# A change to a kernel

A Trainium2 kernel in raw Bass. Each change is traced through the code before it is run; then its result is given, and at the end why.

## The inputs

From the reference program:

~~~python
kernel_name = 'mk_macaron_d2_jaxref_r8_98ced8'
~~~

The reference program's inputs, by name, type and shape:

~~~text
L0_attn_x: float32 [2, 1024, 128]
L0_attn_W_attn: float32 [128, 384]
L0_attn_b_attn: float32 [384]
L0_attn_W_proj: float32 [128, 128]
L0_attn_b_proj: float32 [128]
L0_ffn_gate_w: float32 [8, 128]
L0_ffn_gate_bias: float32 [8]
L0_ffn_w1: float32 [8, 256, 128]
L0_ffn_w2: float32 [8, 128, 256]
L0_ffn_w3: float32 [8, 256, 128]
L0_ffn_sw1: float32 [256, 128]
L0_ffn_sw2: float32 [128, 256]
L0_ffn_sw3: float32 [256, 128]
L1_attn_Wq: float32 [128, 128]
L1_attn_bq: float32 [128]
L1_attn_Wk: float32 [128, 128]
L1_attn_bk: float32 [128]
L1_attn_Wv: float32 [128, 128]
L1_attn_bv: float32 [128]
L1_attn_Wo: float32 [128, 128]
L1_attn_bo: float32 [128]
L1_attn_rel_bias: float32 [32, 16]
L1_attn_W1: float32 [128, 128]
L1_attn_b1: float32 [128]
L1_attn_W2: float32 [128, 128]
L1_attn_b2: float32 [128]
L1_ffn_attn_norm_w: float32 [128]
L1_ffn_ffn_norm_w: float32 [128]
L1_ffn_qkv_w: float32 [128, 1536]
L1_ffn_qkv_b: float32 [1536]
L1_ffn_proj_w: float32 [1024, 128]
L1_ffn_proj_b: float32 [128]
L1_ffn_attn_sink: float32 [16]
L1_ffn_gate_w: float32 [128, 32]
L1_ffn_gate_b: float32 [32]
L1_ffn_W_up: float32 [32, 128, 256]
L1_ffn_W_down: float32 [32, 128, 128]
~~~

## The kernel

This version passes the check below. Parts that the changes do not touch are left out, as marked.

~~~python
import numpy as np
import concourse.bass as bass
from concourse import mybir
from contextlib import ExitStack
F32 = mybir.dt.float32
F32R = mybir.dt.float32r
BF16 = mybir.dt.bfloat16
U32 = mybir.dt.uint32
ACT = mybir.ActivationFunctionType
ALU = mybir.AluOpType
AX = mybir.AxisListType.X
D = 128
B, L = 2, 1024
T = B * L
NC = 512
NCH = T // NC
# ... lines 17 to 19 left out
def chunk(n, width=NC):
    return slice(n * width, (n + 1) * width)
class Phase:
# ... lines 23 to 25 left out
    def __enter__(self):
        self.stack, self.semaphores = ExitStack(), []
        return self
    def __exit__(self, *what):
        self.stack.__exit__(*what)
# ... lines 31 to 36 left out
    def sb(self, name, shape, dt=F32):
        return self.stack.enter_context(self.nc.sbuf_tensor(f"{self.tag}_{name}", shape, dt))
    def ps(self, name, shape=(128, NC), dt=F32):
        return self.stack.enter_context(self.nc.psum_tensor(f"{self.tag}_{name}", list(shape), dt))
    def sem(self, name):
        self.semaphores.append(self.nc.alloc_semaphore(f"{self.tag}_{name}"))
        return self.semaphores[-1]
    def block(self):
        return self.stack.enter_context(self.nc.Block())
# ... lines 46 to 61 left out
        block = p.block()
        @block.sync
        def _(sp):
            for name in sbuf:
                if name in dram:
                    sp.dma_start(sbuf[name][:], dram[name]).then_inc(loaded, 16)
            sp.wait_ge(loaded, 16 * sum(name in dram for name in sbuf))
        @block.gpsimd
        def _(pool):
            pool.memset(sbuf["zero_bf"][:], 0.0).then_inc(zeroed, 1)
            pool.memset(sbuf["mean_w"][:], 1.0 / D).then_inc(zeroed, 1)
            pool.wait_ge(zeroed, 2)
def feature_norm(nc, tag, sbuf, src, dst, eps, center=True, weight=None, second=None,
                 early=None):
    with Phase(nc, tag) as p:
        mean = [p.ps(f"mean{n}") for n in range(3)] if center else None
        power = p.ps("power", [128, NT])
        spread = [p.ps(f"spread{n}") for n in range(NCH)]
# ... lines 80 to 95 left out
        block = p.block()
        x = dst if center else src
        per_chunk = NC // 128
        @block.sync
        def _(sp):
            if early is not None:
                early.load(sp)
        def lay(engine, n, columns, columns_done, into, done):
            engine.wait_ge(columns_done, 1)
            engine.tensor_tensor(
                into[:, chunk(n)].rearrange("p (t c) -> p t c", c=128),
                sbuf["ident"][:].unsqueeze(1).to_broadcast([128, per_chunk, 128]),
                columns[:, chunk(n, per_chunk)].unsqueeze(2).to_broadcast([128, per_chunk, 128]),
                ALU.mult).then_inc(done[n % 2], 1)
        @block.gpsimd
        def _(pool):
            pool.memset(eps_col[:], eps / D ** 2).then_inc(eps_set, 1)
            for n in range(1, NCH, 2):
                lay(pool, n, inv, inv_done, diagonal, diagonals)
            for n in range(1, NCH if second is not None else 0, 2):
                lay(pool, n, inv2, inv2_done, diagonal2, diagonals2)
        @block.tensor
        def _(pe):
            if center:
                for n in range(NCH):
# ... lines 121 to 130 left out
            for n in range(NCH):
# ... lines 132 to 134 left out
            for n in range(NCH if second is not None else 0):
# ... lines 136 to 141 left out
        def _(act):
            for n in range(NCH):
                if center:
                    act.wait_ge(centered, n + 1)
                act.activation(square[:, chunk(n)], x[:, chunk(n)], ACT.Square).then_inc(squared, 1)
            act.wait_ge(eps_set, 1)
            act.wait_ge(power_done, 1)
            act.activation(dev[:], power[:], ACT.Sqrt, bias=eps_col[:, 0:1],
                           scale=1.0 / D ** 2).then_inc(dev_done, 1)
            if second is not None:
                act.wait_ge(column, 2)
                act.activation(dev[:], inv2[:], ACT.Sqrt, bias=eps_col[:, 0:1],
                               scale=1.0 / D ** 4).then_inc(dev2_done, 1)
        @block.vector
        def _(dve):
            if center:
                for n in range(NCH):
# ... lines 159 to 168 left out
            for n in range(0, NCH, 2):
                lay(dve, n, inv, inv_done, diagonal, diagonals)
            if second is not None:
# ... lines 172 to 176 left out
                for n in range(0, NCH, 2):
                    lay(dve, n, inv2, inv2_done, diagonal2, diagonals2)
            if center:
                dve.wait_ge(centered, NCH)
            for n in range(NCH):
# ... lines 182 to 197 left out
            dve.wait_ge(scaled, NCH)
def router(nc, tag, sbuf, h, cut_h, gate, bias, combine_dram, E, K, softmax_first):
    with Phase(nc, tag) as p:
        logits = p.ps("logits", [128, NT, E])
        turned = [p.ps(f"turned{n}") for n in range(NCH)]
# ... lines 203 to 214 left out
        block = p.block()
# ... lines 216 to 220 left out
        def _(pe):
            for t in range(NT):
                mm = pe.matmul(logits[:, t, :], h[:, chunk(t, 128)], gate[:, 0:E], start=True, stop=True)
            mm.then_inc(logits_done, 1)
            pe.wait_ge(combine_done, 1)
            for t in range(NT):
                mm = pe.transpose(turned[t // 4][0:E, chunk(t % 4, 128)], combine[:, t, :],
                                  sbuf["ident"][:])
                if t % 4 == 3:
                    mm.then_inc(turned_done, 1)
        @block.scalar
        def _(act):
            for n in range(NCH):
                act.activation(cut_h[0][:, chunk(n)], h[:, chunk(n)], ACT.Copy).then_inc(high_done, 1)
            act.wait_ge(shifted, 1)
            if softmax_first:
                act.activation(scores[:], biased[:], ACT.Exp).then_inc(exp_done, 1)
            else:
                act.activation(picked[:, :, 0:K], top[:, :, 0:K], ACT.Exp).then_inc(exp_done, 1)
            for n in range(NCH):
                act.wait_ge(turned_done, n + 1)
                act.activation(combine_T[:, chunk(n)], turned[n][0:E, :], ACT.Copy).then_inc(copied, 1)
# ... lines 243 to 290 left out
        def _(pool):
            pool.memset(ones[:], 1.0).then_inc(ones_set, 1)
            pool.wait_ge(ones_set, 1)
            for n in range(NCH):
                pool.wait_ge(high_done, n + 1)
                pool.tensor_tensor(cut_h[1][:, chunk(n)], h[:, chunk(n)], cut_h[0][:, chunk(n)],
                                   ALU.subtract).then_inc(low_done, 1)
            pool.wait_ge(low_done, NCH)
        @block.sync
        def _(sp):
            if softmax_first:
                sp.wait_ge(ones_set, 1)
                sp.dma_start(combine_dram[E:E + 1, :], ones[:]).then_inc(stored, 16)
            sp.wait_ge(copied, NCH)
            sp.dma_start(combine_dram[0:E, :], combine_T[:]).then_inc(stored, 16)
            sp.wait_ge(stored, 32 if softmax_first else 16)
def cut_parts(phase):
    return phase.sb("h_high", [128, T], F32R), phase.sb("h_low", [128, T], F32R)
def experts(nc, tag, sbuf, cut_h, x, weights, combine_dram, halves, routed, shared, inner=None):
    steps = NCH * halves
# ... lines 311 to 315 left out
    with Phase(nc, tag) as p:
        y = [p.ps(f"y{n}") for n in range(NCH)]
        gate_up = [p.ps(f"gate_up{s}", [128, 2, NC]) for s in range(2)]
# ... lines 319 to 326 left out
        gated = [p.sb(f"gated{s}", [128, NC]) for s in range(SLOTS)]
        hidden = [p.sb(f"hidden{s}", [128, NC]) for s in range(SLOTS)]
        high = [p.sb(f"high{s}", [128, NC], F32R) for s in range(SLOTS)]
        low = [p.sb(f"low{s}", [128, NC], F32R) for s in range(SLOTS)]
# ... lines 331 to 340 left out
        block = p.block()
# ... lines 342 to 405 left out
        def _(pe):
            pe.sem_inc(down_done, EXPERT_CREDIT)
            for n in range(NCH):
                pe.matmul(y[n][:], sbuf["zero_bf"][:, 0:128], sbuf["zero_bf"][:, :], start=True,
                          stop=False, skip_group_check=True)
            def up(it, j):
                slot, n, half = place(j % (2 * steps))
# ... lines 413 to 415 left out
                for which in range(2):
                    at = slice(half * 256 + which * 128, half * 256 + which * 128 + 128)
                    for part, (a, b) in enumerate([(w_high, h_high), (w_high, h_low), (w_low, h_high)]):
                        mm = pe.matmul(gate_up[j % 2][:, which, :], a[slot][:, at], b[:, chunk(n)],
                                       start=(part == 0), stop=(part == 2))
                mm.then_inc(gate_up_done, 1)
            def down(it, j):
                slot, n, half = place(j)
                if j % steps == 0:
                    pe.wait_ge(down_low_done, it * 2 + slot + 1 + 2)
                if j % BY_POOL == BY_POOL - 1:
                    pe.wait_ge(low_done[1], it * (2 * steps // BY_POOL) + (j + 1) // BY_POOL)
                else:
                    pe.wait_ge(low_done[0], it * (2 * steps - 2 * steps // BY_POOL) + j + 1 - j // BY_POOL)
                for a, b in [(down_high, high), (down_low, high), (down_high, low)]:
                    mm = pe.matmul(y[n][:], a[slot][:, chunk(half, 128)], b[j % SLOTS][:], start=False,
                                   stop=False, skip_group_check=True)
                mm.then_inc(down_done, 1)
            for j in range(LEAD):
                up(0, j)
            left = steps if shared else 2 * steps
            def step(it, j, following):
                if not (isinstance(it, int) and j + LEAD >= left):
                    up(it, j + LEAD)
                down(it, j)
            pair_steps(pe, step)
        @block.scalar
        def _(act):
            def silu(it, j):
                act.wait_ge(gate_up_done, it * (2 * steps) + j + 1)
                act.activation(gated[j % SLOTS][:], gate_up[j % 2][:, 0, :], ACT.Silu
                               ).then_inc(silu_done, 1)
            def cut_weights(loaded, k, slot):
                act.wait_ge(w_loaded[slot], loaded * 16)
                act.activation(w_high[slot][:], w[slot][:], ACT.Copy).then_inc(w_high_done, 1)
            def cut_down(loaded, k, slot):
                act.wait_ge(down_loaded[slot], loaded * 16)
                act.wait_ge(down_done, k * steps - steps + EXPERT_CREDIT)
                act.activation(down_high[slot][:], w_down[slot][:], ACT.Copy).then_inc(down_high_done, 1)
            def step(it, j, following):
                if not (isinstance(it, int) and j + 1 == left):
                    silu(it, j + 1)
                act.wait_ge(hidden_done, it * (2 * steps) + j + 1 + EXPERT_CREDIT)
                act.activation(high[j % SLOTS][:], hidden[j % SLOTS][:], ACT.Copy).then_inc(high_done, 1)
                at = (it + 1 + j // steps, following, (j // steps + 1) % 2)
                if following is not None and j % steps == CUT_AT:
                    cut_weights(*at)
                if following is not None and j % steps == CUT_DOWN_AT:
                    cut_down(*at)
            left = steps if shared else 2 * steps
            cut_weights(1, 0, 0)
            cut_down(1, 0, 0)
            silu(0, 0)
            pair_steps(act, step)
        @block.vector
        def _(dve):
            dve.sem_inc(product_done, STEP_CREDIT)
            dve.sem_inc(hidden_done, EXPERT_CREDIT)
            if inner is not None:
                dve.scalar_tensor_tensor(out=x[:], in0=inner[:], scalar=0.5, in1=x[:], op0=ALU.mult,
                                         op1=ALU.add).then_inc(inner_added, 1)
            def step(it, j, following):
                slot, n, half = place(j)
                s = j % SLOTS
                dve.wait_ge(silu_done, it * (2 * steps) + j + 1)
                dve.tensor_tensor(hidden[s][:], gate_up[j % 2][:, 1, :], gated[s][:],
                                  ALU.mult).then_inc(product_done, 1)
                if j % BY_POOL:
                    cut_hidden(dve, it, j - 1)
                if j % steps == 0:
                    dve.wait_ge(share_loaded[slot], it * 16 + 16)
                dve.wait_ge(product_done, it * (2 * steps) + j + 1 + STEP_CREDIT)
                dve.tensor_tensor(hidden[s][:], hidden[s][:], share[slot][:, chunk(n)],
                                  ALU.mult).then_inc(hidden_done, 1)
            pair_steps(dve, step)
            if inner is not None:
                dve.wait_ge(inner_added, 1)
            dve.wait_ge(down_done, total * steps + EXPERT_CREDIT)
            for n in range(NCH):
                dve.scalar_tensor_tensor(out=x[:, chunk(n)], in0=y[n][:], scalar=0.5,
                                         in1=x[:, chunk(n)], op0=ALU.mult,
                                         op1=ALU.add).then_inc(x_done, 1)
            dve.wait_ge(x_done, NCH)
HEADS, KV, DH = 16, 4, 64
# ... lines 500 to 506 stand in the diff
        v_acc = [p.ps(f"v_acc{s}", [128, KV * DH]) for s in range(2)]
        w, cos, sin = early["win_qkv_w"], early["win_cos"], early["win_sin"]
        bias, v_bias = early["win_qk_b"], early["win_v_b"]
        w_high = [p.sb(f"w_high{s}", [128, 256], F32R) for s in range(W_SLOTS)]
        w_low = [p.sb(f"w_low{s}", [128, 256], F32R) for s in range(W_SLOTS)]
        h_high, h_low = p.sb("h_high", [128, T], F32R), p.sb("h_low", [128, T], F32R)
# ... lines 513 to 518 stand in the diff
                                                 p.sem("rotated"))
        v_done, v_copied = p.sem("v_done"), p.sem("v_copied")
        block = p.block()
# ... lines 522 to 528 stand in the diff
            for t in range(NT):
                if t >= 2:
                    pe.wait_ge(v_copied, t - 1)
                pe.matmul(v_acc[t % 2][:], h[:, chunk(t, 128)], w[:, V_AT:], start=True,
                          stop=True).then_inc(v_done, 1)
            pe.wait_ge(h_low_done, NCH)
            for i, (m, n) in enumerate(items):
                if n == 0:
                    pe.wait_ge(w_low_done, m + 1)
                if i >= ROT:
                    pe.wait_ge(sin_done, i - ROT + 1)
                for which in range(2):
                    for part, (a, b) in enumerate([(w_high, h_high), (w_high, h_low), (w_low, h_high)]):
                        mm = pe.matmul(acc[i % ROT][:, which, :], a[m % W_SLOTS][:, chunk(which, 128)],
                                       b[:, chunk(n)], start=(part == 0), stop=(part == 2))
                mm.then_inc(acc_done, 1)
        @block.scalar
        def _(act):
            for n in range(NCH):
                act.activation(h_high[:, chunk(n)], h[:, chunk(n)], ACT.Copy).then_inc(h_high_done, 1)
            early.wait(act)
            for m in range(BLOCKS):
                if m >= W_SLOTS:
                    act.wait_ge(acc_done, (m - W_SLOTS + 1) * NCH)
                act.activation(w_high[m % W_SLOTS][:], w[:, chunk(m, 256)], ACT.Copy
                               ).then_inc(w_high_done, 1)
        @block.vector
        def _(dve):
            def cut(m):
                dve.wait_ge(w_high_done, m + 1)
                dve.tensor_tensor(w_low[m % W_SLOTS][:], w[:, chunk(m, 256)], w_high[m % W_SLOTS][:],
                                  ALU.subtract).then_inc(w_low_done, 1)
            for n in range(NCH):
                dve.wait_ge(h_high_done, n + 1)
                dve.tensor_tensor(h_low[:, chunk(n)], h[:, chunk(n)], h_high[:, chunk(n)],
                                  ALU.subtract).then_inc(h_low_done, 1)
            early.wait(dve)
            for t in range(NT):
                dve.wait_ge(v_done, t + 1)
                dve.tensor_tensor(v[:, t + 1, :], v_acc[t % 2][:], v_bias[:], ALU.add).then_inc(v_copied, 1)
                if t >= NT - W_SLOTS:
                    cut(t - (NT - W_SLOTS))
            for i, (m, n) in enumerate(items):
                if i >= 4:
                    dve.wait_ge(rotated, i - 3)
                dve.wait_ge(acc_done, i + 1)
                pairs = [(by_cos, cos, cos_done), (by_sin, sin, sin_done)]
                for which, (into, factor, done) in enumerate(pairs):
                    dve.scalar_tensor_tensor(out=into[i % 4][:], in0=acc[i % ROT][:, which, :],
                                             scalar=bias[:, which, m:m + 1], in1=factor[:, chunk(n % 2)],
                                             op0=ALU.add, op1=ALU.mult).then_inc(done, 1)
                if n == 1 and W_SLOTS <= m + W_SLOTS - 1 < BLOCKS:
                    cut(m + W_SLOTS - 1)
            dve.wait_ge(v_copied, NT)
        @block.gpsimd
        def _(pool):
            pool.memset(k[:, :, 0:128], 0.0).then_inc(zeroed, 1)
            pool.memset(v[:, 0, :], 0.0).then_inc(zeroed, 1)
            for i in range(len(items)):
                pool.wait_ge(cos_done, i + 1)
                pool.wait_ge(sin_done, i + 1)
                pool.tensor_tensor(target(i), by_cos[i % 4][:], by_sin[i % 4][:], ALU.add
                                   ).then_inc(rotated, 1)
            pool.wait_ge(rotated, len(items))
            pool.wait_ge(zeroed, 2)
HEAD_ORDER = [0, 2, 1, 3]
def window_attention(nc, tag, sbuf, dram, q, k, v, spare):
    UNITS = NT * KV
    scale = DH ** -0.5
    with Phase(nc, tag) as p:
        scores = [p.ps(f"scores{s}", [128, REP, 256]) for s in range(2)]
        turned = p.ps("turned", [128, 2, REP * 128])
        outs = [p.ps(f"outs{s}") for s in range(2)]
        mask = p.sb("mask", [128, 2, 256], BF16)
        mask_f = p.sb("mask_f", [128, 2, 256])
        ident_bf = p.sb("ident_bf", [128, 128], BF16)
        sink = p.sb("sink", [128, 2, HEADS])
        probs = [p.sb(f"probs{s}", [128, REP, 256])[:] for s in range(2)]
        probs += [spare[:, s * 1024:(s + 1) * 1024].rearrange("p (r c) -> p r c", r=REP) for s in range(2)]
        probs_T = [p.sb(f"probs_T{s}", [128, 2, REP * 128]) for s in range(4)]
# ... lines 609 to 619 left out
        block = p.block()
        @block.sync
        def _(sp):
            sp.dma_start(mask_f[:], dram["win_mask"]).then_inc(loaded, 16)
            sp.dma_start(sink[:, 0, :], dram["win_sink"]).then_inc(loaded, 16)
        @block.tensor
        def _(pe):
            pe.wait_ge(masked, 2)
            def score(u):
                t, j = u // KV, u % KV
# ... lines 630 to 652 left out
            def out(pair, kt):
# ... lines 654 to 659 left out
                for e in range(2):
                    mm = pe.matmul(outs[pair % 2][64 * e:64 * e + 64, :],
                                   v[:, t + kt, (j + e) * DH:(j + e + 1) * DH],
# ... lines 663 to 676 left out
        def _(dve):
# ... lines 678 to 686 left out
            def with_sink(u):
                j, s = u % KV, u % 4
# ... lines 689 to 692 left out
            def less_maximum(u):
                j, s = u % KV, u % 4
# ... lines 695 to 732 left out
        def _(act):
# ... lines 734 to 747 left out
            def copy_out(pair):
                t, half = pair // 2, pair % 2
                act.wait_ge(out_done, pair + 1)
                act.activation(q[:, 4 * half:4 * half + 4, chunk(t, 128)],
# ... lines 752 to 763 left out
def project(nc, tag, pieces, early, name, resid, out, load=False):
    count = len(pieces)
    with Phase(nc, tag) as p:
        acc = [p.ps(f"acc{n}") for n in range(NCH)]
        w, b = early[name + "_w"], early[name + "_b"]
        acc_done, added = p.sem("acc_done"), p.sem("added")
        block = p.block()
        @block.sync
        def _(sp):
            if load:
                early.load(sp)
        @block.tensor
        def _(pe):
            early.wait(pe)
            for n in range(NCH):
                for c in range(count):
                    mm = pe.matmul(acc[n][:], w[:, c, :], pieces[c][:, chunk(n)], start=(c == 0),
                                   stop=(c == count - 1))
                mm.then_inc(acc_done, 1)
        @block.vector
        def _(dve):
            early.wait(dve)
            for n in range(NCH):
                dve.wait_ge(acc_done, n + 1)
                dve.scalar_tensor_tensor(out=out[:, chunk(n)], in0=acc[n][:], scalar=b[:, 0:1],
                                         in1=resid[:, chunk(n)], op0=ALU.add,
                                         op1=ALU.add).then_inc(added, 1)
            dve.wait_ge(added, NCH)
def window_block(nc, tag, sbuf, dram, x, h):
    with Phase(nc, tag) as p:
        u = p.sb("u", [128, T])
        with Phase(nc, tag + "s") as inner:
            q = inner.sb("q", [128, 8, T])
            k = inner.sb("k", [128, KV, T + 128])
            v = inner.sb("v", [128, NT + 1, KV * DH])
# ... lines 799 to 818 left out
def transform(nc, tag, h, early, name, out):
    with Phase(nc, tag) as p:
# ... lines 821 to 823 left out
        block = p.block()
        @block.tensor
        def _(pe):
            early.wait(pe)
            for i in range(NCH):
                pe.matmul(acc[i][:], w[:, 0, :], h[:, chunk(i)], start=True, stop=True).then_inc(acc_done, 1)
        @block.scalar
        def _(act):
            early.wait(act)
            for i in range(NCH):
                act.wait_ge(acc_done, i + 1)
                act.activation(out[:, chunk(i)], acc[i][:], ACT.Identity, bias=b[:, 0:1]).then_inc(copied, 1)
class Narrow:
    def __init__(self, phase, dram, positions_split):
# ... lines 838 to 840 left out
        self.q_slot = [phase.sb(f"q_slot{s}", [128, 2, 4, NC], BF16) for s in range(3)]
# ... lines 842 to 858 left out
    def store_part(self, sp):
# ... lines 860 to 863 left out
        for half in range(2):
            dst = self.dram["q_parts"][i, :, half, :, :].rearrange("d n q -> n d q")
            if self.positions_split:
                self.stores += self.store(sp, dst, self.q_parts[64 * half:64 * half + 64, i, :], self.stored)
                continue
            for b in range(B):
                sp.dma_start(dst[b * NH:(b + 1) * NH, :, :],
                             self.q_parts[:, i, chunk(2 * b + half)]).then_inc(self.stored, 16)
# ... lines 872 to 887 left out
def qkv_in_parts(nc, tag, dram, narrow, h, early, name, v):
    ROT = 6
    positions_split = narrow.positions_split
    order = ([2] if v is not None else []) + [0, 1]
    VALUES = NCH if v is not None else 0
    items = [(m, n) for m in order for n in range(NCH)]
    with Phase(nc, tag) as p:
        acc = [p.ps(f"acc{s}") for s in range(ROT)]
        w, b = early[name + "_w"], early[name + "_b"]
        rest = [p.sb(f"rest{s}", [128, NC]) for s in range(ROT)]
# ... lines 898 to 900 left out
        block = p.block()
# ... lines 902 to 904 left out
        def _(sp):
            if v is not None:
                sp.wait_ge(v_done, VALUES)
                narrow.store(sp, dram["v_heads"][:, 0, :, :], v[:], narrow.v_stored)
            for m, i in narrow.unstored[:1 if positions_split else 2 * PARTS]:
                sp.wait_ge(cut[i], NCH * (m + 1))
                narrow.store_part(sp)
        @block.gpsimd
        def _(pool):
            narrow.prepare_values(pool)
            narrow.prepare_slots(pool, [0, 1])
            pool.wait_ge(narrow.set, narrow.sets)
        @block.tensor
        def _(pe):
            early.wait(pe)
            for i, (m, n) in enumerate(items):
                if i - ROT in range(VALUES):
                    pe.wait_ge(v_done, i - ROT + 1)
                elif i >= ROT:
                    pe.wait_ge(left[0], i - ROT - VALUES + 1)
                pe.matmul(acc[i % ROT][:], w[:, m, :], h[:, chunk(n)], start=True, stop=True
                          ).then_inc(acc_done, 1)
# ... lines 927 to 930 left out
        def _(act):
            early.wait(act)
            for i in range(len(items) + 2):
                if i < VALUES:
                    m, n = items[i]
                    act.wait_ge(acc_done, i + 1)
                    act.activation(v[:, chunk(n)], acc[i % ROT][:], ACT.Identity, bias=b[:, m:m + 1]
                                   ).then_inc(v_done, 1)
                for piece in range(PARTS):
                    if i - piece in pieces:
                        act.wait_ge(left[piece], i - piece - VALUES + 1)
                        act.activation(part(i - piece, piece), rest[(i - piece) % ROT][:], ACT.Copy
                                       ).then_inc(cut[piece], 1)
        @block.vector
        def _(dve):
            early.wait(dve)
            for i in range(VALUES, len(items) + PARTS - 1):
                if i < len(items):
                    if i - ROT in pieces:
                        dve.wait_ge(cut[PARTS - 1], i - ROT - VALUES + 1)
                    dve.wait_ge(acc_done, i + 1)
                    m = items[i][0]
                    dve.tensor_scalar(rest[i % ROT][:], acc[i % ROT][:], b[:, m:m + 1], None,
                                      ALU.add).then_inc(left[0], 1)
                for piece in range(1, PARTS):
                    k = i - piece
                    if k in pieces:
                        dve.wait_ge(cut[piece - 1], k - VALUES + 1)
                        dve.wait_ge(left[piece - 1], k - VALUES + 1)
                        dve.tensor_tensor(rest[k % ROT][:], rest[k % ROT][:], part(k, piece - 1),
                                          ALU.subtract).then_inc(left[piece], 1)
def narrow_attention(nc, tag, sbuf, dram, narrow, causal):
    scale = HD ** -0.5 if causal else 1.0
    granules = []
    for qh in range(2):
        for kt in range(GRANULE_TILES):
            lo = max(qh * NC, kt * 128) if causal else qh * NC
            if lo < (qh + 1) * NC:
                granules.append((qh, kt, lo, (qh + 1) * NC - lo))
    items = []
    for qh in range(2):
        for qt in range(4 * qh, 4 * qh + 4):
            for hh in range(4):
                keys = (qt + 1) * 128 if causal else L
                items += [("score", qt, hh, k0, min(NC, keys - k0)) for k0 in range(0, keys, NC)]
# ... lines 976 to 985 left out
    with Phase(nc, tag) as p:
        m_bank = [p.ps(f"m_bank{s}") for s in range(3)]
        e_bank = [p.ps(f"e_bank{s}", [128, 2, NC]) for s in range(2)]
# ... lines 989 to 991 left out
        probs = [p.sb(f"probs{s}", [128, 4, NC]) for s in range(2)]
        o_sb = [p.sb(f"o_sb{s}", [128, NC]) for s in range(2)]
# ... lines 994 to 1010 left out
        block = p.block()
# ... lines 1012 to 1103 left out
        def _(pe):
# ... lines 1105 to 1123 left out
            def scores(group, s, g, pair):
# ... lines 1125 to 1128 left out
                for a in range(2):
                    hh = 2 * pair + a
                    diagonal = causal and lo == kt * 128
                    mm = pe.matmul(e_bank[pair][:, a, 0:width], k_slot[s][:, hh, chunk(kt, 128)],
                                   q_slot[s][:, qh, hh, lo - qh * NC:], start=True, stop=not diagonal)
# ... lines 1134 to 1137 left out
            def values(group, s, g):
# ... lines 1139 to 1144 left out
                at = lo - qh * NC
# ... lines 1146 to 1173 left out
        def _(dve):
            dve.sem_inc(m_taken, 3)
            def m_item(group, s, m):
# ... lines 1177 to 1185 left out
                dve.tensor_reduce(maxima[:, k0 // NC, col:col + 1], bank[:, 0:width], AX,
# ... lines 1187 to 1239 left out
        block = p.block()
        heads = narrow.v_heads
        @block.gpsimd
        def _(pool):
            narrow.prepare_slots(pool, [2])
            pool.wait_ge(narrow.set, narrow.sets)
        @block.tensor
        def _(pe):
            early.wait(pe)
            for t in range(NT):
                if t >= 4:
                    pe.wait_ge(copied, t - 3)
                pe.matmul(acc[t % 4][:], h[:, chunk(t, 128)], w[:], start=True, stop=True
                          ).then_inc(acc_done, 1)
        @block.vector
        def _(dve):
            early.wait(dve)
            for t in range(NT):
                b_at, kt = t // GRANULE_TILES, t % GRANULE_TILES
                dve.wait_ge(acc_done, t + 1)
                dve.tensor_tensor(heads[:, 4 * b_at:4 * b_at + 4, kt, :, 0:HD],
                                  acc[t % 4][:].rearrange("p (g e d) -> p g e d", g=4, e=4),
                                  b[:].rearrange("p (g e d) -> p g e d", g=4, e=4),
                                  ALU.add).then_inc(copied, 1)
# ... lines 1264 to 1270 left out
        block = p.block()
# ... lines 1272 to 1294 left out
        def _(dve):
            dve.wait_ge(compact_loaded, 16)
            dve.reciprocal(compact[:], compact[:]).then_inc(inverted, 1)
            dve.wait_ge(loaded, 16 * count)
            dve.tensor_tensor(att[:], att[:], inverse[:], ALU.mult).then_inc(scaled, 1)
            dve.wait_ge(scaled, 1)
            if add is not None:
                dve.tensor_tensor(att[:], att[:], extra[:], ALU.add).then_inc(scaled, 1)
                dve.wait_ge(scaled, 2)
# ... lines 1304 to 1317 left out
def turn_values(nc, tag, sbuf, dram, narrow, v_true):
    width = 2 * SPAN + 2
    with Phase(nc, tag) as p:
# ... lines 1321 to 1325 left out
        table_acc = p.ps("table_acc", [NH, 2, NC])
# ... lines 1327 to 1331 left out
        block = p.block()
        heads = narrow.v_heads
        @block.sync
        def _(sp):
            sp.dma_start(hot[:], dram["bucket_hot"]).then_inc(table_loaded, 16)
            sp.dma_start(rel[:], dram["rel_bias"]).then_inc(table_loaded, 16)
            sp.wait_ge(narrow.v_stored, 16 * HD)
            for b in range(B):
                sp.dma_start(v[:, b, :], dram["v_heads"][b * NH:(b + 1) * NH, 0, :, :]).then_inc(loaded, 16)
            sp.wait_ge(table_copied, 2)
            sp.dma_start(dram["bias_table"], table[:]).then_inc(table_stored, 16)
            narrow.store_part(sp)
            sp.wait_ge(table_stored, 16)
        @block.gpsimd
        def _(pool):
            narrow.prepare_slots(pool, [2])
            pool.wait_ge(narrow.set, narrow.sets)
        @block.tensor
        def _(pe):
            pe.wait_ge(table_loaded, 32)
            pe.matmul(table_acc[:, 0, :], rel[:], hot[:, 0:NC], start=True, stop=True).then_inc(table_done, 1)
            pe.matmul(table_acc[:, 1, 0:width - NC], rel[:], hot[:, NC:width], start=True,
                      stop=True).then_inc(table_done, 1)
            pe.wait_ge(loaded, 16 * B)
            for t in range(2 * NT):
                if t == NT:
                    pe.wait_ge(sorted_, B)
                if t >= 4:
                    pe.wait_ge(copied, t - 3)
                src = v if t < NT else ordered
                pe.transpose(acc[t % 4][:], src[:, (t % NT) // 8, chunk(t % 8, 128)],
                             sbuf["ident"][:]).then_inc(done, 1)
        @block.scalar
        def _(act):
            act.wait_ge(table_done, 2)
            act.activation(table[:, 0:NC], table_acc[:, 0, :], ACT.Copy).then_inc(table_copied, 1)
            act.activation(table[:, NC:width], table_acc[:, 1, 0:width - NC], ACT.Copy).then_inc(table_copied, 1)
            act.wait_ge(loaded, 16 * B)
            for b in range(B):
                act.activation(ordered[:, b, :].rearrange("p (t c) -> p c t", c=NH),
                               v[:, b, :].rearrange("p (c t) -> p c t", c=NH), ACT.Copy
                               ).then_inc(sorted_, 1)
        @block.vector
        def _(dve):
            for t in range(2 * NT):
                b, kt = (t % NT) // 8, t % 8
                dve.wait_ge(done, t + 1)
                if t < NT:
                    dve.tensor_copy(heads[:, 4 * b:4 * b + 4, kt, :, 0:HD],
                                    acc[t % 4][:].rearrange("p (g e d) -> p g e d", g=4, e=4)
                                    ).then_inc(copied, 1)
                else:
                    dve.tensor_copy(v_true[:, b, kt, :], acc[t % 4][:]).then_inc(copied, 1)
# ... lines 1385 to 1390 left out
        after = p.sb("after", [128, B, 6, 128])
        before = p.sb("before", [128, B, 6, 128])
# ... lines 1393 to 1398 left out
        block = p.block()
# ... lines 1400 to 1402 left out
        def _(sp):
            sp.dma_start(flip[:], dram["flip"]).then_inc(loaded, 16)
            base = dram["bias_table"]
            for h in range(NH):
                if h >= 4:
                    sp.wait_ge(head_done, h - 3)
                src = bass.AP(tensor=base.tensor, offset=base.offset + h * width,
                              ap=[[1, 128], [1, 640]])
                sp.dma_start(window[h % 4][:], src).then_inc(window_loaded[h % 4], 16)
            sp.wait_ge(out_copied, NT)
            for b in range(B):
                sp.dma_start(dram["bias_out"][b * NH:(b + 1) * NH, :, :], out[:, chunk(b, L)]
                             ).then_inc(narrow.bias_stored, 16)
# ... lines 1416 to 1448 left out
        def _(pool):
            for i in range(6):
                for s, sums in enumerate((after, before)):
                    at = 5 - i if s == 0 else i
                    tile = at + 2 if s == 0 else at
                    if i == 0:
                        pool.tensor_copy(sums[:, :, at, :], v[:, :, tile, :]).then_inc(summed[s], 1)
                    else:
                        pool.wait_ge(summed[s], i)
                        pool.tensor_tensor(sums[:, :, at, :], sums[:, :, at + 1 if s == 0 else at - 1, :],
                                           v[:, :, tile, :], ALU.add).then_inc(summed[s], 1)
        @block.scalar
        def _(act):
            while narrow.unstored:
                narrow.store_part(act)
            for t in range(NT):
                b, qt = t // 8, t % 8
                act.wait_ge(turn_done, t + 1)
                act.activation(out[:, chunk(b, L)].rearrange("p (c t) -> p c t", c=NH)[:, :, chunk(qt, 8)],
                               turned[t % 2][:].rearrange("p (t c) -> p c t", c=NH),
                               ACT.Copy).then_inc(out_copied, 1)
        @block.vector
        def _(dve):
            for g in range(4):
                dve.wait_ge(head_done, 4 * g + 4)
                for b in range(B):
                    last = dve.tensor_copy(
                        mixed[:, b, :, chunk(g, 32)].rearrange("p t (e d) -> p e t d", e=4),
                        acc[g % 2][:, :, chunk(b, 64)].rearrange("p e (t d) -> p e t d", d=HD))
                last.then_inc(group_copied, 1)
# ... lines 1479 to 1481 left out
        block = p.block()
        @block.vector
        def _(dve):
            dve.tensor_tensor(x[:], x[:], y[:], ALU.add).then_inc(added, 1)
            dve.wait_ge(added, 1)
# ... lines 1487 to 1501 left out
        project(nc, tag + "z", [h], early, "enc_o", u, u)
        feature_norm(nc, tag + "f", sbuf, u, u, 0.0)
        transform(nc, tag + "h", u, early, "enc_1", h)
        project(nc, tag + "i", [h], early, "enc_2", u, u)
        feature_norm(nc, tag + "j", sbuf, u, u, 0.0)
        add_to(nc, tag + "k", x, u)
def mixture(nc, tag, sbuf, dram, x, h):
    feature_norm(nc, tag + "n", sbuf, x, h, EPS)
    with Phase(nc, tag) as p:
        cut_h = cut_parts(p)
        router(nc, tag + "r", sbuf, h, cut_h, sbuf["moe_gate"], sbuf["moe_bias"][:], dram["combine8"],
               8, 2, True)
        experts(nc, tag + "e", sbuf, cut_h, x, dram["moe_w"], dram["combine8"], halves=2, routed=8,
                shared=True)
def build(nc, dram, out):
    Phase.cleared = []
    with ExitStack() as stack:
        sbuf = {}
        for name, shape, dt in [
            ("x", [128, T], F32), ("ident", [128, 128], F32), ("mean_w", [128, 128], F32),
            ("zero_bf", [128, NC], BF16), ("iota", [128, 32], F32),
            ("moe_gate", [128, 8], F32), ("moe_bias", [128, 8], F32),
            ("win_norm", [128, 2], F32), ("win_gate", [128, 32], F32), ("win_gate_b", [128, 32], F32),
        ]:
            sbuf[name] = stack.enter_context(nc.sbuf_tensor(name, shape, dt))
        x = sbuf["x"]
        load_constants(nc, dram, sbuf)
        h = stack.enter_context(nc.sbuf_tensor("h", [128, T], F32))
        mixture(nc, "f1", sbuf, dram, x, h)
        causal_block(nc, "a1", sbuf, dram, x, h)
        mixture(nc, "f2", sbuf, dram, x, h)
        window_block(nc, "g1", sbuf, dram, x, h)
        encoder_block(nc, "b1", sbuf, dram, x, h)
        window_block(nc, "g2", sbuf, dram, x, h)
        with Phase(nc, "store") as p:
            stored = p.sem("stored")
            block = p.block()
            @block.sync
            def _(sp):
                sp.dma_start(out, x[:]).then_inc(stored, 16)
                sp.wait_ge(stored, 16)
def host_arrays(i):
    a = {}
    f = lambda v: np.ascontiguousarray(v, dtype=np.float32)
    a["x"] = f(np.asarray(i["L0_attn_x"]).reshape(T, D).T)
    a["ident"] = f(np.eye(128))
    a["iota"] = f(np.tile(np.arange(32), (128, 1)))
    a["moe_gate"] = f(np.asarray(i["L0_ffn_gate_w"]).T)
    a["moe_bias"] = f(np.tile(np.asarray(i["L0_ffn_gate_bias"]), (128, 1)))
    w1, w2, w3 = (np.concatenate([np.asarray(i[f"L0_ffn_w{k}"]), np.asarray(i[f"L0_ffn_sw{k}"])[None]])
                  for k in (1, 2, 3))
    packed = []
    for half in range(2):
        rows = slice(half * 128, half * 128 + 128)
        packed += [w1[:, rows, :].transpose(0, 2, 1), w3[:, rows, :].transpose(0, 2, 1)]
    for half in range(2):
        packed.append(w2[:, :, half * 128:half * 128 + 128].transpose(0, 2, 1))
    a["moe_w"] = f(np.concatenate(packed, axis=2))
    w, b = np.asarray(i["L0_attn_W_attn"]), np.asarray(i["L0_attn_b_attn"])
    a["attn_qk_w"] = f(w[:, :256].reshape(D, 2, D))
    a["attn_qk_b"] = f(b[:256].reshape(2, D).T)
    a["attn_v_w"], a["attn_v_b"] = f(w[:, 256:]), f(np.tile(b[256:], (128, 1)))
    a["attn_proj_w"] = f(np.asarray(i["L0_attn_W_proj"])[:, None, :])
    a["attn_proj_b"] = f(np.asarray(i["L0_attn_b_proj"])[:, None])
    r, c = np.arange(128)[:, None], np.arange(128)[None, :]
    a["causal_mask"] = f(np.stack([np.where(c <= r, 0.0, MASKED), np.where(c >= r, 0.0, MASKED)], 1))
    e = lambda name: np.asarray(i["L1_attn_" + name])
    a["enc_qkv_w"] = f(np.stack([e(n).T for n in ("Wq", "Wk", "Wv")], 1))
    a["enc_qkv_b"] = f(np.stack([e(n) for n in ("bq", "bk", "bv")], 1))
    for name, w, b in (("o", "Wo", "bo"), ("1", "W1", "b1"), ("2", "W2", "b2")):
        a[f"enc_{name}_w"], a[f"enc_{name}_b"] = f(e(w).T[:, None, :]), f(e(b)[:, None])
    a["rel_bias"] = f(e("rel_bias"))
    a["flip"] = f(np.eye(128)[::-1])
    apart = np.arange(2 * SPAN + 2) - SPAN
    n = np.abs(apart)
    exact = BUCKETS // 4
    large = exact + (np.log(np.maximum(n, 1).astype(np.float32) / exact) / np.log(128 / exact)
                     * (BUCKETS // 2 - exact)).astype(np.int32)
    bucket = (apart < 0) * (BUCKETS // 2) + np.where(n < exact, n, np.minimum(large, BUCKETS // 2 - 1))
    a["bucket_hot"] = f(bucket[None, :] == np.arange(BUCKETS)[:, None])
# ... lines 1582 to 1591 stand in the diff
    position = np.arange(L, dtype=np.float32) / np.float32(32.0)
    frequency = np.float32(1.0) / np.float32(150000.0) ** (np.arange(0, DH, 2, dtype=np.float32) / np.float32(DH))
    angle = (position[None, :] * frequency[:, None]).astype(np.float32)
    rows = np.tile(np.repeat(np.arange(DH // 2), 2), 2)
    sign = np.where(np.arange(128) % 2 == 0, -1.0, 1.0)[:, None]
    a["win_cos"], a["win_sin"] = f(np.cos(angle)[rows]), f(np.sin(angle)[rows] * sign)
    qi, ki = np.arange(128)[:, None], np.arange(128)[None, :]
    before, own = np.where(ki >= qi, 0.0, MASKED), np.where(ki <= qi, 0.0, MASKED)
    masks = np.stack([np.concatenate([before, own], 1), np.concatenate([np.full((128, 128), MASKED), own], 1)], 1)
    a["win_mask"] = f(masks)
    sink = g("attn_sink")
    a["win_sink"] = f(np.tile(sink.reshape(KV, REP)[:, HEAD_ORDER].reshape(-1), (128, 1)))
    a["win_norm"] = f(np.stack([g("attn_norm_w"), g("ffn_norm_w")], 1))
    proj = g("proj_w").reshape(2, 2, REP, DH, D)[:, :, HEAD_ORDER]
    a["win_proj_w"] = f(proj.transpose(1, 3, 0, 2, 4).reshape(128, 8, D))
    a["win_proj_b"] = f(g("proj_b")[:, None])
    a["win_gate"], a["win_gate_b"] = f(g("gate_w")), f(np.tile(g("gate_b"), (128, 1)))
    up = g("W_up")
    a["win_experts"] = f(np.concatenate([up[:, :, 128:], up[:, :, :128], g("W_down")], axis=2))
    return a
SCRATCH = {"combine8": ([9, T], F32), "combine32": ([32, T], F32),
           "q_parts": ([PARTS, HD, 2, B * NH, NC], BF16), "k_parts": ([B * NH, PARTS, HD, L], BF16),
           "v_heads": ([B * NH, 1, HD, L], F32), "bias_out": ([B * NH, HD, L], F32),
           "bias_table": ([NH, 2 * SPAN + 2], F32),
           "inverse_totals": ([B * NH, L], F32), "heads_out": ([B * NH, HD + 1, L], F32)}
def declare(nc, arrays):
    dram = {name: nc.dram_tensor(f"in_{name}", list(a.shape), mybir.dt.from_np(a.dtype),
                                 kind="ExternalInput").ap() for name, a in arrays.items()}
    for name, (shape, dt) in SCRATCH.items():
        dram[name] = nc.dram_tensor(f"scratch_{name}", shape, dt).ap()
    out = nc.dram_tensor("out_0", [D, T], F32, kind="ExternalOutput").ap()
    return dram, out
def kernel(**inputs):
    import concourse.bacc as bacc
    from concourse.bass_utils import run_bass_kernel_spmd as run
    arrays = host_arrays(inputs)
    nc = bacc.Bacc("TRN2", target_bir_lowering=False, num_devices=1)
    dram, out = declare(nc, arrays)
    build(nc, dram, out)
    r = run(nc, [{f"in_{name}": a for name, a in arrays.items()}], core_ids=[0])
    return np.ascontiguousarray(r.results[0]["out_0"].T).reshape(B, L, D)
~~~

## The check

Each version is built for the chip and then run in the instruction-level simulator with its race detector on. The run must end, and the outputs must be finite and agree with the reference within bounds. A version can fail by a data race, a semaphore race, a deadlock, NaN or inf, wrong values, a read of memory that it has not written, or a refusal by the build. The simulator fills memory that was never written with NaN and refuses most reads of bytes that still belong to an earlier tile.

## Change 1, to the kernel above

~~~diff
--- before.py
+++ after.py
@@ -500,7 +500,7 @@
 REP = HEADS // KV
 WINDOW = 128
 def window_qkv(nc, tag, h, q, k, v, early):
-    ROT, BLOCKS, W_SLOTS = 3, 12, 3
+    ROT, BLOCKS, W_SLOTS = 3, 10, 3
     V_AT = BLOCKS * 256
     with Phase(nc, tag) as p:
         acc = [p.ps(f"acc{s}", [128, 2, NC]) for s in range(ROT)]
@@ -513,6 +513,7 @@
         by_cos = [p.sb(f"by_cos{s}", [128, NC]) for s in range(4)]
         by_sin = [p.sb(f"by_sin{s}", [128, NC]) for s in range(4)]
         zeroed = p.sem("zeroed")
+        upper_spread, lower_spread = p.sem("upper_spread"), p.sem("lower_spread")
         h_high_done, h_low_done = p.sem("h_high_done"), p.sem("h_low_done")
         w_high_done, w_low_done = p.sem("w_high_done"), p.sem("w_low_done")
         acc_done, cos_done, sin_done, rotated = (p.sem("acc_done"), p.sem("cos_done"), p.sem("sin_done"),
@@ -522,7 +523,18 @@
         items = [(m, n) for m in range(BLOCKS) for n in range(NCH)]
         def target(i):
             m, n = items[i]
-            return q[:, m, chunk(n)] if m < 8 else k[:, m - 8, 128 + n * NC:128 + (n + 1) * NC]
+            return k[:, 2 * m, 128 + n * NC:128 + (n + 1) * NC] if m < 2 else q[:, m - 2, chunk(n)]
+        @block.sync
+        def _(sp):
+            for m in range(2):
+                sp.wait_ge(rotated, NCH * (m + 1))
+                for half in (0, 64):
+                    sp.dma_start(k[half:half + 64, 2 * m + 1, 128:], k[64:128, 2 * m, 128:]
+                                 ).then_inc(upper_spread, 16)
+            for m in range(2):
+                sp.wait_ge(upper_spread, 32 * (m + 1))
+                sp.dma_start(k[64:128, 2 * m, 128:], k[0:64, 2 * m, 128:]).then_inc(lower_spread, 16)
+            sp.wait_ge(lower_spread, 32)
         @block.tensor
         def _(pe):
             early.wait(pe)
@@ -1582,10 +1594,9 @@
     g = lambda name: np.asarray(i["L1_ffn_" + name])
     w, b = g("qkv_w"), g("qkv_b")
     k_at, v_at = HEADS * DH, HEADS * DH + KV * DH
-    columns = np.concatenate([np.arange(k_at)] + [np.tile(np.arange(k_at + j * DH, k_at + (j + 1) * DH), 2)
-                                                  for j in range(KV)])
+    columns = np.concatenate([np.arange(k_at, v_at), np.arange(k_at)])
     partners = columns.reshape(-1, 2)[:, ::-1].reshape(-1)
-    both = np.stack([columns.reshape(12, 128), partners.reshape(12, 128)], 1)
+    both = np.stack([columns.reshape(10, 128), partners.reshape(10, 128)], 1)
     a["win_qkv_w"] = f(np.concatenate([w[:, both.reshape(-1)], w[:, v_at:]], axis=1))
     a["win_qk_b"] = f(b[both].transpose(2, 1, 0))
     a["win_v_b"] = f(np.tile(b[v_at:], (128, 1)))
~~~

### Trace

1. The diff, hunk by hunk.
- `BLOCKS` goes from 12 to 10. `V_AT` becomes 2560 instead of 3072, and `items` has 40 entries instead of 48.
- Two semaphores are added, `upper_spread` and `lower_spread`.
- `target(i)` sends blocks 0 and 1 to `k[:, 0]` and `k[:, 2]`, and blocks 2 to 9 to `q[:, 0]` to `q[:, 7]`.
- A new `@block.sync` body issues four copies on `upper_spread`, then two on `lower_spread`, all between partitions of `k`.
- On the host, `columns` holds the keys once (256 columns) and then the queries (1024), and `both` is reshaped to 10 by 128.

2. Host layout. `np.arange(k_at, v_at)` is 256 columns and `np.arange(k_at)` is 1024, so 1280 = 10 × 128. Block 0 holds key heads 0 (partitions 0 to 63) and 1 (64 to 127), and block 1 holds heads 2 and 3. Partners swap neighbours inside each pair, and 128 is even, so no pair crosses a block. The packed weight has 10 × 256 + 256 = 2816 columns, and `V_AT` = 2560 is where the values begin. `a["win_qk_b"]` becomes [128, 2, 10], read with `bias[:, which, m:m + 1]` for m up to 9. The tables `win_cos` and `win_sin` repeat over each 64 rows, so they fit two different heads in one block. The tile behind `early["win_qkv_w"]` is declared in lines left out; whether its shape follows the array is not shown.

3. Loops that depend on `BLOCKS`. The scalar engine loops `m` from 0 to 9 and waits `acc_done` at `(m - 2) * 4`, so m = 9 needs 28, reached after block 6. The vector engine cuts blocks 0, 1, 2 at t = 13, 14, 15, then `cut(m + 2)` when n = 1 and m + 2 < 10, so m = 1 to 7 give `cut(3)` to `cut(9)`.
Does m = 1 in fact produce cut 3, with the condition `W_SLOTS <= m + W_SLOTS - 1`? At m = 1, 3 <= 3 holds. The vector engine reaches cut 3 at item 5, after `acc_done` 6. It waits for `w_high_done` 4, which needs `acc_done` 4. Cut 9 comes at item 29, after `acc_done` 30, and needs `acc_done` 28. No cycle arises. `w_low` slot 0 is rewritten by cut 3 after `acc_done` 6, past block 0's four items.

4. Meaning of the copies. The former form had head j in both halves of `k[:, j]`. After block 0, `k[:, 0]` holds heads 0 and 1.
- The first two copies put `k[64:128, 0]` (head 1) into both halves of `k[:, 1]`.
- The `lower_spread` copy puts `k[0:64, 0]` (head 0) over `k[64:128, 0]`.
- The same for m = 1 with slots 2 and 3.

The final contents match the old form provided each upper copy has read `k[64:128, 2m]` before the lower copy overwrites it. Columns are `128:`, 2048 wide, while the pool's memset covers `0:128` of all four slots, so these do not overlap. Both sides are F32 SBUF, 64 partitions, dim 0 stepping one row, which is a plain copy legal on the sync queue.

5. First waits. `sp.wait_ge(rotated, NCH * (m + 1))` is 4 for m = 0 and 8 for m = 1. Only the pool increments `rotated`, one per item, and items 0 to 3 are block 0, items 4 to 7 block 1. Each copy is therefore issued after the rotation it reads. The pool never writes `k[:, 0:4, 128:]` after item 7, since later targets are `q`.

6. Second waits. The order on the sync queue is:
- wait `rotated` 4, copies A0 and A1 (slot 1), each +16 on `upper_spread`;
- wait `rotated` 8, copies B0 and B1 (slot 3), each +16 on `upper_spread`;
- wait `upper_spread` 32, copy C0 over `k[64:128, 0]`;
- wait `upper_spread` 64, copy C1 over `k[64:128, 2]`;
- wait `lower_spread` 32.

Is the value 32 tied to A0 and A1? All four copies have been issued before the wait for 32, and together they add 64. The only thing between A and B is `rotated`, which comes from the pool and says nothing about A0 or A1 landing. The Trainium skill's page on DMA states that completion is not FIFO per issuing engine, and that two DMAs in flight sharing one semaphore let a later one's early engine increments fill an earlier one's count. So 32 can be made of B0 and B1, or of a mixture, with A0 or A1 unfinished.

7. Consequence. If 32 is met by B's increments, C0 overwrites `k[64:128, 0, 128:]` while A0 or A1 may still read it, and the two have no other order. Could the time taken by block 1 hide it? Four further items separate the issues, and A0 will probably have landed by then, but that is timing and not an edge. Sharing the queue gives no completion order either. A race detector that looks at the orderings sees a wait for 32 with 64 units of unordered increments outstanding.

8. The remaining waits. `upper_spread` 64 is the whole total and needs all four copies. `lower_spread` 32 is the total of C0 and C1, so the end of the phase is covered. `rotated` gets its last pool wait at 40. `k`'s padding and `v` are unaffected. No deadlock appears: the pool and vector engines do not wait on either new semaphore.

9. Weighing. The arithmetic and the layout come out consistent, and values would probably be right in the simulated timing. The fault is the wait `sp.wait_ge(upper_spread, 32 * (m + 1))` at m = 0, which increments from either pair of copies can meet. A data race on `k[64:128, 0]` ranks second. The unseen shape of the weight tile stays a small uncertainty. The forecast is that the race detector reports a semaphore race on `upper_spread`.

Verdict before the run: it fails with a semaphore race (chance of passing: 8 in 100).

### Result

The version failed with a semaphore race.

~~~text
SemaphoreRace: SP (I-7394) waits for semaphore $123 g1q_upper_spread >= 32, which can be met by SP (I-7388) (incremented it to 16), SP (I-7389) (incremented it to 32) and also by SP (I-7391) (incremented it to 48), SP (I-7392) (incremented it to 64): on hardware the wait may pass after either.
~~~

## Trying a fix

Step 6 found this fault: in the message, I-7388 and I-7389 are the block 0 copies, I-7391 and I-7392 those of block 1, and I-7394 waits for 32 of the 64 issued. A repair must count all 64 before either overwrite; one wait ahead of the loop does.

~~~diff
--- before.py
+++ after.py
@@ -532,6 +532,6 @@
                     sp.dma_start(k[half:half + 64, 2 * m + 1, 128:], k[64:128, 2 * m, 128:]
                                  ).then_inc(upper_spread, 16)
+            sp.wait_ge(upper_spread, 64)
             for m in range(2):
-                sp.wait_ge(upper_spread, 32 * (m + 1))
                 sp.dma_start(k[64:128, 2 * m, 128:], k[0:64, 2 * m, 128:]).then_inc(lower_spread, 16)
             sp.wait_ge(lower_spread, 32)
~~~

Four upper copies add 16 each, so 64 is the whole total and no subset meets it; both lower copies then follow every read of the rows they overwrite. No increment is added, and neither lower copy feeds the wait, so no deadlock arises. The final wait for 32 on lower_spread is also a total. A fault in left-out code that uses the new layout remains possible, but the printed layout is consistent. Chance of passing: 90 in 100.

The patched version passed the check.

The run confirms the single wait for 64; the patched version was not run on a chip. It cures the fault but adds more order than needed: the first lower copy now also waits for both block 1 copies and gives up any overlap with them. "A repair must count all 64 before either overwrite" is too strong: with a semaphore per pair, each overwrite can wait for 32 of its own.

## Why change 1 failed

Where DMA increments not yet waited for meet a wait, an increment that the wait does not count is safe only if ordered after the wait or after the increments it counted; block 1's copies had neither order. The Trainium skill's DMA page gives the ground: completion is not FIFO per issuing engine. Before the change, the pool wrote both halves from doubled columns, without copies.

The trace in hindsight. The forecast of a semaphore race was right, and step 6 decided it. Step 7 goes too far with "the two have no other order": within one ring, a later packet's write does come after an earlier packet's read. The data race on `k[64:128, 0]` that step 9 ranks second was not reported. Step 2 left the shape of the tile behind `early["win_qkv_w"]` to unprinted lines; the pass of the patched version settles that it fits the array, and it bears out the layout of steps 2 and 4.

To carry over. When a wait asks for less than the total of its semaphore, check that each increment it does not count is ordered after the wait or after the increments it counts. Where neither holds, wait for the whole total issued so far, wait before the next group is issued, or give each group its own semaphore.
